# A change to a kernel

A Trainium2 kernel in raw Bass for eight cores. Each change is traced through the code before it is run; then its result is given, and at the end why.

## The reference

~~~python
import numpy as np
import jax
import jax.numpy as jnp
def _softmax(x, axis=-1):
    return jax.nn.softmax(x, axis=axis)
def _gelu(x):
    return jax.nn.gelu(x, approximate=True)
def _silu(x):
    return jax.nn.silu(x)
def _sigmoid(x):
    return jax.nn.sigmoid(x)
def _layernorm(x, axis=-1, eps=1e-5):
    m = jnp.mean(x, axis=axis, keepdims=True)
    v = jnp.var(x, axis=axis, keepdims=True)
    return (x - m) / jnp.sqrt(v + eps)
def _scatter_add(tgt, idx, src, axis=0):
    return tgt.at[idx].add(src)
def _segment_sum(src, seg, n):
    return jax.ops.segment_sum(src, seg, n)
kernel_name = 'mk_prb_d1_jaxref_2048_fada21'
def setup_inputs(seed: int = 0):
    np.random.seed(seed)
    _w = jnp.asarray
    def _L0_attn_setup():
        import jax, jax.numpy as jnp
        import numpy as np
        H = 2048
        I = 4096
        N = 128
        HEADS = 64
        P = 64
        K = 4
        CHUNK = 256
        DT_MIN, DT_MAX = (0.0, 100.0)
        EPS = 1e-05
        def segsum(x):
            T = x.shape[-1]
            cs = jnp.cumsum(x, axis=-1)
            d = cs[..., :, None] - cs[..., None, :]
            mask = jnp.tril(jnp.ones((T, T), dtype=bool))
            return jnp.where(mask, d, -jnp.inf)
        key = jax.random.key(seed)
        ks = jax.random.split(key, 8)
        return {'hidden_states': jax.random.normal(ks[0], (2, 4096, H), jnp.float32), 'in_proj_w': jax.random.normal(ks[1], (2 * (I + N) + HEADS, H), jnp.float32) * 0.02, 'conv_w': jax.random.normal(ks[2], (I + 2 * N, 1, K), jnp.float32) * 0.2, 'conv_b': jax.random.normal(ks[3], (I + 2 * N,), jnp.float32) * 0.02, 'dt_bias': jax.random.uniform(ks[4], (HEADS,), jnp.float32), 'A_log': jnp.log(jax.random.uniform(ks[5], (HEADS,), jnp.float32, 1.0, 16.0)), 'D': jnp.ones((HEADS,), jnp.float32), 'norm_w': jnp.ones((I,), jnp.float32), 'out_proj_w': jax.random.normal(ks[6], (H, I), jnp.float32) * 0.02}
    _L0_attn_in = _L0_attn_setup()
    def _L0_ffn_setup():
        import jax, jax.numpy as jnp
        import numpy as np
        D = 2048
        H_TOTAL = 8192
        E = 8
        K = 2
        HE = H_TOTAL // E
        B, S = (2, 2048)
        key = jax.random.key(seed)
        ks = jax.random.split(key, 8)
        scale_up = 1.0 / np.sqrt(D)
        scale_dn = 1.0 / np.sqrt(HE)
        return {'x': jax.random.normal(ks[0], (B, S, D), dtype=jnp.float32), 'Wg1': jax.random.normal(ks[1], (E, D), dtype=jnp.float32) * 0.02, 'Wg2': jax.random.normal(ks[2], (E, E), dtype=jnp.float32) * 0.2, 'Wup': jax.random.uniform(ks[3], (E, HE, D), dtype=jnp.float32, minval=-scale_up, maxval=scale_up), 'bup': jax.random.uniform(ks[4], (E, HE), dtype=jnp.float32, minval=-scale_up, maxval=scale_up), 'Wdown': jax.random.uniform(ks[5], (E, D, HE), dtype=jnp.float32, minval=-scale_dn, maxval=scale_dn), 'bdown': jax.random.uniform(ks[6], (E, D), dtype=jnp.float32, minval=-scale_dn, maxval=scale_dn)}
    _L0_ffn_in = _L0_ffn_setup()
    _d = {
        "L0_attn_hidden_states": _L0_attn_in["hidden_states"],
        "L0_attn_in_proj_w": _L0_attn_in["in_proj_w"],
        "L0_attn_conv_w": _L0_attn_in["conv_w"],
        "L0_attn_conv_b": _L0_attn_in["conv_b"],
        "L0_attn_dt_bias": _L0_attn_in["dt_bias"],
        "L0_attn_A_log": _L0_attn_in["A_log"],
        "L0_attn_D": _L0_attn_in["D"],
        "L0_attn_norm_w": _L0_attn_in["norm_w"],
        "L0_attn_out_proj_w": _L0_attn_in["out_proj_w"],
        "L0_ffn_Wg1": _L0_ffn_in["Wg1"],
        "L0_ffn_Wg2": _L0_ffn_in["Wg2"],
        "L0_ffn_Wup": _L0_ffn_in["Wup"],
        "L0_ffn_bup": _L0_ffn_in["bup"],
        "L0_ffn_Wdown": _L0_ffn_in["Wdown"],
        "L0_ffn_bdown": _L0_ffn_in["bdown"],
    }
    _x0 = _d["L0_attn_hidden_states"]
    _d["L0_attn_hidden_states"] = jax.random.normal(jax.random.fold_in(jax.random.key(seed), 1), (8, 2048, 2048), dtype=_x0.dtype)
    del _x0
    return _d
def reference(L0_attn_hidden_states, L0_attn_in_proj_w, L0_attn_conv_w, L0_attn_conv_b, L0_attn_dt_bias, L0_attn_A_log, L0_attn_D, L0_attn_norm_w, L0_attn_out_proj_w, L0_ffn_Wg1, L0_ffn_Wg2, L0_ffn_Wup, L0_ffn_bup, L0_ffn_Wdown, L0_ffn_bdown):
    def _L0_attn_ref(hidden_states, in_proj_w, conv_w, conv_b, dt_bias, A_log, D, norm_w, out_proj_w):
        import jax, jax.numpy as jnp
        import numpy as np
        H = 2048
        I = 4096
        N = 128
        HEADS = 64
        P = 64
        K = 4
        CHUNK = 256
        DT_MIN, DT_MAX = (0.0, 100.0)
        EPS = 1e-05
        def segsum(x):
            T = x.shape[-1]
            cs = jnp.cumsum(x, axis=-1)
            d = cs[..., :, None] - cs[..., None, :]
            mask = jnp.tril(jnp.ones((T, T), dtype=bool))
            return jnp.where(mask, d, -jnp.inf)
        b, l, _ = hidden_states.shape
        zxbcdt = hidden_states @ in_proj_w.T
        z, xBC, dt = jnp.split(zxbcdt, [I, I + (I + 2 * N)], axis=-1)
        conv = jax.lax.conv_general_dilated(xBC.transpose(0, 2, 1), conv_w, (1,), [(K - 1, 0)], dimension_numbers=('NCH', 'OIH', 'NCH'), feature_group_count=I + 2 * N)
        xBC = jax.nn.silu((conv + conv_b[None, :, None]).transpose(0, 2, 1))
        x, B, C = jnp.split(xBC, [I, I + N], axis=-1)
        A = -jnp.exp(A_log)
        dt = jnp.clip(jax.nn.softplus(dt + dt_bias), DT_MIN, DT_MAX)
        X = x.reshape(b, l, HEADS, P) * dt[..., None]
        Adt = dt * A
        c = l // CHUNK
        Xc = X.reshape(b, c, CHUNK, HEADS, P)
        Bc = B.reshape(b, c, CHUNK, N)
        Cc = C.reshape(b, c, CHUNK, N)
        Ac = Adt.reshape(b, c, CHUNK, HEADS).transpose(0, 3, 1, 2)
        A_cum = jnp.cumsum(Ac, axis=-1)
        L = jnp.exp(segsum(Ac))
        Y_diag = jnp.einsum('bcln,bcsn,bhcls,bcshp->bclhp', Cc, Bc, L, Xc)
        decay_states = jnp.exp(A_cum[..., -1:] - A_cum)
        states = jnp.einsum('bcln,bhcl,bclhp->bchpn', Bc, decay_states, Xc)
        states = jnp.concatenate([jnp.zeros_like(states[:, :1]), states], axis=1)
        chunk_A = jnp.pad(A_cum[..., -1], ((0, 0), (0, 0), (1, 0)))
        decay_chunk = jnp.exp(segsum(chunk_A))
        new_states = jnp.einsum('bhzc,bchpn->bzhpn', decay_chunk, states)
        prev_states = new_states[:, :-1]
        Y_off = jnp.einsum('bcln,bchpn,bhcl->bclhp', Cc, prev_states, jnp.exp(A_cum))
        y = (Y_diag + Y_off).reshape(b, l, HEADS, P)
        y = y + x.reshape(b, l, HEADS, P) * D[None, None, :, None]
        y = y.reshape(b, l, I)
        yf = y.astype(jnp.float32)
        yf = yf * jax.lax.rsqrt(jnp.mean(yf * yf, axis=-1, keepdims=True) + EPS)
        yf = yf * jax.nn.silu(z.astype(jnp.float32))
        y = (norm_w * yf).astype(hidden_states.dtype)
        return y @ out_proj_w.T
    def _L0_ffn_ref(x, Wg1, Wg2, Wup, bup, Wdown, bdown):
        import jax, jax.numpy as jnp
        import numpy as np
        D = 2048
        H_TOTAL = 8192
        E = 8
        K = 2
        HE = H_TOTAL // E
        B, S = (2, 2048)
        Bd, Sd, Dd = x.shape
        T = Bd * Sd
        xt = x.reshape(T, Dd)
        logits = jnp.tanh(xt @ Wg1.T) @ Wg2.T
        _, top_idx = jax.lax.top_k(logits, K)
        top_logits = jnp.take_along_axis(logits, top_idx, axis=1)
        top_scores = jax.nn.softmax(top_logits.astype(jnp.float32), axis=1).astype(logits.dtype)
        rows = jnp.arange(T)[:, None]
        scores = jnp.zeros_like(logits).at[rows, top_idx].set(top_scores)
        up = jnp.einsum('td,ehd->teh', xt, Wup) + bup
        h = jax.nn.silu(up)
        down = jnp.einsum('teh,eoh->teo', h, Wdown) + bdown
        out = jnp.einsum('te,teo->to', scores, down)
        return out.reshape(Bd, Sd, Dd)
    x = L0_attn_hidden_states
    xn = _layernorm(x, axis=-1)
    x = x + _L0_attn_ref(xn, L0_attn_in_proj_w, L0_attn_conv_w, L0_attn_conv_b, L0_attn_dt_bias, L0_attn_A_log, L0_attn_D, L0_attn_norm_w, L0_attn_out_proj_w) + _L0_ffn_ref(xn, L0_ffn_Wg1, L0_ffn_Wg2, L0_ffn_Wup, L0_ffn_bup, L0_ffn_Wdown, L0_ffn_bdown)
    return x
~~~

## The kernel

This version passes the check below. Parts that the changes do not touch are left out, as marked.

~~~python
import contextlib
import numpy as np
import concourse.bass as bass
import concourse.mybir as mybir
from concourse.bass_utils import run_bass_kernel_spmd
F32 = mybir.dt.float32
BF16 = mybir.dt.bfloat16
I32 = mybir.dt.int32
AF = mybir.ActivationFunctionType
ALU = mybir.AluOpType
AX = mybir.AxisListType
T = 2048
# ... lines 13 to 19 left out
CH = 128
NCH = T // CH
EXP = 8
HE = 1024
KT = D // 128
NTT = T // 128
HT = T // 2
# ... lines 27 to 30 left out
WROW = KT * HE
NHALF = 68
FAR = 1e6
C_DESC, C_KEEP, C_THR, C_EP1, C_BIO, C_ONE = 0, 128, 256, 272, 280, 320
C_T16, C_PIX, C_CL1, C_LOM, C_IOM, C_N = 328, 344, 345, 346, 347, 475
class Count:
    def __init__(self, *names):
        self.n = len(names)
        self.at = {name: k + 1 for k, name in enumerate(names)}
    def __call__(self, i, name):
        return i * self.n + self.at[name]
class Kernel:
# ... lines 43 to 45 left out
    def sem(self, name):
        return self.stack.enter_context(self.nc.semaphore(name))
# ... lines 48 to 51 left out
    def sb(self, name, shape, dt, scope=None, side=None):
        st = scope if scope is not None else self.stack
        if side is None:
            return st.enter_context(self.nc.sbuf_tensor(name, list(shape), dt))
        return st.enter_context(self.nc.sbuf_tensor(name, list(shape), dt, side=side))
    def build(self):
        nc = self.nc
        self.x_h = self.din("x", [T, D])
        self.wz_h = self.din("wz", [8, 128, KT * 512])
# ... lines 61 to 79 left out
        self.negHE_h = self.din("negHE", [24, 8 * CH])
        self.one3_h = self.din("one3", [3, CH])
# ... lines 82 to 84 left out
        self.xg_h = self.dint("xg", [32, 2, 128, 8 * 128], BF16)
        self.scoh_h = self.dint("scoh", [128, 128], BF16)
        self.csA_h = self.dint("csA", [NCH, 3, NH, CH], BF16)
        self.csB_h = self.dint("csB", [NCH, NH, 3, CH], BF16)
# ... lines 89 to 92 left out
        self.wob_h = self.dint("wob", [3, 128, 32 * 512], BF16)
        self.ygt_h = self.dint("ygt", [NCH, 128, I4], BF16)
        self.idf = self.sb("idf_s", [128, 128], F32)
        self.id16 = self.sb("id16", [128, 128], BF16)
        self.tril = self.sb("tril_s", [128, 128], F32)
        self.cconst = self.sb("cconst", [128, 2], F32)
        self.epsc = self.cconst[:, 0:1]
        self.onec = self.cconst[:, 1:2]
        self.sli = self.sb("sli", [128, 32], I32)
        self.wts = self.sb("wts", [128, 32], F32)
        self.eqT = self.sb("eqT", [16, NBLK], BF16)
        self.bup = self.sb("bup16", [16, HE], BF16)
        self.wi = self.sb("wi", [128, NBLK], I32)
# ... lines 106 to 109 left out
        self.pall = self.stack.enter_context(nc.psum_tensor("psumAll", [128, 4096], F32))
        self.pb = [self.pall[:, i * 512:(i + 1) * 512] for i in range(8)]
        self.s_wz = [self.sem(f"wz_loaded{b}") for b in range(2)]
# ... lines 113 to 122 left out
        self.wz = [self.early[:, b * KT * 512:(b + 1) * KT * 512] for b in range(2)]
# ... lines 124 to 134 left out
        self.ya0, self.yb0 = [self.late[:, I4 + b * D:I4 + (b + 1) * D] for b in range(2)]
# ... lines 136 to 150 left out
        self.gg = [carve(256, True) for b in range(2)]
# ... lines 152 to 167 left out
        self.s_x = [self.sem(f"xc_loaded{b}") for b in range(2)]
        self.s_zl = [self.sem(f"z_loaded{b}") for b in range(3)]
        self.s_hd = [self.sem(f"hd_loaded{b}") for b in range(2)]
        self.s_xst = [self.sem(f"x_stored{b}") for b in range(2)]
# ... lines 172 to 181 left out
        fs, c = divmod(k, NCH)
# ... lines 183 to 186 left out
        fs, c = divmod(k, NCH)
# ... lines 188 to 190 left out
        fs, cq = divmod(g, 4)
# ... lines 192 to 196 left out
        fs, c = divmod(k, NCH)
# ... lines 198 to 200 left out
    def gather_rows(self, e, last, t, ya, yb):
        b = t % 2
        for y, sem, c in ((ya, self.s_ya[b], t), (yb, self.s_yb[b], NTT + t)):
            e.indirect_dma_start(y, None, self.ys_h,
                                 bass.IndirectOffsetOnAxis(self.sli[:, c:c + 1], 0),
                                 bounds_check=last, oob_is_err=False).then_inc(sem, 16)
    def load_h(self, e, b):
        e.dma_start(self.hd[b % 2], self.ht_h[b]).then_inc(self.s_hd[b % 2], 16)
    def phase1(self):
# ... lines 210 to 216 left out
        wz, s_wz = self.wz, self.s_wz
# ... lines 218 to 226 left out
        s_x = [self.sem(f"x_loaded{b}") for b in range(3)]
# ... lines 228 to 243 left out
        s_zm = self.sem("za_matmul")
# ... lines 245 to 345 left out
        def scalar(e):
            def lnexp(t):
                e.wait_ge(s_st, t + 1)
                e.activation(lnst[:, t * 8 + 2:t * 8 + 3], lnst[:, t * 8 + 1:t * 8 + 2], AF.Ln,
                             bias=epsc[:, :]).then_inc(s_ln, 1)
                e.wait_ge(s_ln, t + 1)
                e.activation(lnst[:, t * 8 + 3:t * 8 + 4], lnst[:, t * 8 + 2:t * 8 + 3], AF.Exp,
                             scale=-0.5).then_inc(s_rs, 1)
            def apply(t):
# ... lines 355 to 357 left out
                e.activation(xnf[t % 2][:, :], xt[t % 3][:, :], AF.Identity,
                             scale=lnst[:, t * 8 + 3:t * 8 + 4],
                             bias=lnst[:, t * 8 + 4:t * 8 + 5]).then_inc(s_ap, 1)
# ... lines 361 to 441 left out
    def phase2(self):
        nc, pb, pall = self.nc, self.pb, self.pall
# ... lines 444 to 447 left out
        cacc = [self.sb(f"cacc{b}", [128, HT], F32, st) for b in range(2)]
        xs = [self.sb(f"xs{b}", [128, HT], BF16, st) for b in range(2)]
        xgst = [self.sb(f"xgst{b}", [128, HT], BF16, st) for b in range(2)]
# ... lines 451 to 490 left out
        s_set = self.sem("p2_set")
# ... lines 492 to 498 left out
        s_xst = self.s_xst
        s_r = self.sem("route_dve")
        s_ra = self.sem("route_act")
# ... lines 502 to 570 left out
        users = [job for n in range(NHALF) for job in mid(n) + post(n) if job[0] != "u"]
# ... lines 572 to 585 left out
        def set_user_before(n):
            for m in range(n - 1, -1, -1):
                if conv_set(m) == conv_set(n):
                    return m
# ... lines 590 to 595 stand in the diff
        def sync(e):
            e.dma_start(convw[:, :], self.convw_h).then_inc(s_k, 16)
# ... lines 598 to 610 left out
            for n in range(NHALF):
                j, hf = divmod(n, 2)
# ... lines 613 to 619 stand in the diff
                    e.dma_start(self.scoh_h, scoT).then_inc(s_sco, 16)
                if n == 16:
                    e.wait_ge(s_ra, ra(0, "ds"))
# ... lines 623 to 633 left out
                if n == PRE:
# ... lines 635 to 645 left out
                    for b in range(2):
                        e.wait_ge(s_xst[b], 16 * 4)
# ... lines 648 to 712 left out
        def tensor(e):
# ... lines 714 to 804 left out
            for n in range(NHALF):
                j, hf = divmod(n, 2)
# ... lines 807 to 827 left out
        def scalar(e):
            def tap3(n):
# ... lines 830 to 833 left out
                e.activation(cacc[n % 2][:, :], half_psum(n), AF.Copy,
                             scale=convw[:, j * 4 + 3:j * 4 + 4]).then_inc(s_ct, 1)
            def silu(n):
# ... lines 837 to 840 left out
                dst = self.bct[:, n * HT:(n + 1) * HT] if n < 4 else xs[n % 2][:, :]
                e.activation(dst, cacc[n % 2][:, :], AF.Silu, bias=convb[:, j:j + 1]
                             ).then_inc(s_xs, 1)
            def evict(n):
                i = tr_index(n)
                e.wait_ge(s_tr, i + 1)
                if n < 2:
# ... lines 848 to 856 stand in the diff
                dst = self.csA_h if name[0] == "A" else self.csB_h
                nb_ = int(name[1])
                for c2 in range(2):
                    for i3 in range(3):
                        src = spl[b][c2 * 64:(c2 + 1) * 64, i3 * 512:(i3 + 1) * 512].rearrange(
                            "h (r l) -> h r l", r=4)
                        rows = dst[8 * nb_ + c2:8 * nb_ + 8:2]
# ... lines 864 to 888 left out
            e.activation(l1, l1p, AF.Tanh).then_inc(s_ra, 1)
            e.wait_ge(s_k, 128)
            for n in range(NHALF):
# ... lines 892 to 898 left out
                if n == 2:
                    e.activation(ab, uu, AF.Abs).then_inc(s_ra, 1)
                    e.wait_ge(s_ra, ra(0, "abs"))
                    e.activation(ab, ab, AF.Exp, scale=-1.0).then_inc(s_ra, 1)
                    e.wait_ge(s_ra, ra(0, "exp"))
                    e.wait_ge(s_set, 4)
                    e.activation(ab, ab, AF.Ln, bias=self.onec).then_inc(s_ra, 1)
                    e.activation(eA, alog, AF.Exp).then_inc(s_ra, 1)
                if n == 3:
                    e.wait_ge(s_r, r(0, "dif"))
                    e.activation(th, dif, AF.Tanh, scale=0.5).then_inc(s_ra, 1)
                if n == 10:
                    e.wait_ge(s_r, r(0, "lm"))
                    e.activation(lnd, lnd, AF.Ln).then_inc(s_ra, 1)
                if n == 17:
                    e.wait_ge(s_r, r(0, "dsx"))
                    e.activation(by_group(ea), from_heads(csS), AF.Exp).then_inc(s_ra, 1)
                    e.activation(by_group(gx), from_heads(clS), AF.Exp).then_inc(s_ra, 1)
                    e.activation(dsx, dsx, AF.Exp).then_inc(s_ra, 1)
                for job in post(n):
                    run(job)
# ... lines 920 to 928 stand in the diff
                e.wait_ge(s_r, r(0, name))
            def conv(n):
                j, hf = divmod(n, 2)
                cb, ps, hl = cacc[n % 2], half_psum(n), halo[j % 2]
                e.wait_ge(s_ct, n + 1)
                if hf == 0:
                    e.tensor_copy(hl[:, 0:3], ps[:, HT - 3:HT]).then_inc(s_hl, 1)
                for kk in (2, 1, 0):
# ... lines 937 to 939 left out
                    if hf == 1:
                        e.wait_ge(s_hl, 4 * j + s)
                        e.scalar_tensor_tensor(
                            cb[:, 0:s], hl[:, 3 - s:3], convw[:, j * 4 + kk:j * 4 + kk + 1],
                            cb[:, 0:s], ALU.mult, ALU.add).then_inc(s_hl, 1)
                    if hf == 1 and kk == 0:
                        e.wait_ge(s_hl, 4 * j + 4)
                    e.scalar_tensor_tensor(
                        cb[:, s:HT], ps[:, 0:HT - s], convw[:, j * 4 + kk:j * 4 + kk + 1],
                        cb[:, s:HT], ALU.mult, ALU.add).then_inc(s_cd, 1)
# ... lines 950 to 970 left out
            def top_two():
# ... lines 972 to 978 left out
                e.tensor_tensor(v, ge, cst[:, C_DESC:C_DESC + 128], ALU.mult).then_inc(s_r, 1)
# ... lines 980 to 1069 left out
            def slot_blocks():
                bio = cst[:, C_BIO:C_BIO + NBLK + 1]
                e.tensor_scalar(sdiv, slf, 1.0 / 128, None, ALU.mult).then_inc(s_r, 1)
# ... lines 1073 to 1082 left out
                e.tensor_scalar(vals[:, :, 0:NBLK], oh39, cst[:, C_PIX:C_PIX + 1], None,
                                ALU.mult).then_inc(s_r, 1)
# ... lines 1085 to 1103 left out
            def expert_bias():
# ... lines 1105 to 1110 left out
                e.scalar_tensor_tensor(self.bup[:, :], buph, cst[0:16, C_LOM:C_LOM + 1], bupf,
                                       ALU.mult, ALU.add).then_inc(s_r, 1)
            def step_sizes():
                e.wait_ge(s_ra, ra(0, "eA"))
# ... lines 1115 to 1118 left out
                e.scalar_tensor_tensor(heads(aa), heads(dt), -1.0, bm(eA, NCH),
                                       ALU.mult, ALU.mult).then_inc(s_r, 1)
                e.tensor_scalar(lnd, dt, 1e-37, None, ALU.max).then_inc(s_r, 1)
            e.memset(ones16, 1.0).then_inc(s_set, 1)
            e.memset(onesf[:, :], 1.0).then_inc(s_set, 1)
            e.memset(self.epsc, EPS_RMS).then_inc(s_set, 1)
            e.memset(self.onec, 1.0).then_inc(s_set, 1)
            def copy_sum(name, dst):
                e.wait_ge(s_rp, rp(0, name))
                e.tensor_copy(dst, pb[7][:, :]).then_inc(s_r, 1)
            def gate_u(u):
                b, h = divmod(u, 2)
# ... lines 1131 to 1133 left out
                e.scalar_tensor_tensor(h16[b % 2][:, h * 512:(h + 1) * 512], ut[h], 1.0,
                                       pb[5 + h][:, :], ALU.add, ALU.mult).then_inc(s_uh, 1)
            e.wait_ge(s_k, 128)
            logits_in()
            for n in range(NHALF):
# ... lines 1139 to 1168 left out
                if n == 18:
                    e.wait_ge(s_ra, ra(0, "ds"))
# ... lines 1171 to 1183 left out
    def phase3(self):
        nc, pb, pall = self.nc, self.pb, self.pall
        st = contextlib.ExitStack()
        btok = self.btok
        ea, gg, w16, dl, dr, xc = self.ea, self.gg, self.w16, self.dl, self.dr, self.xc
        hd, z16, zt, y, sq = self.hd, self.z16, self.zt, self.y, self.sq
        s_dl, s_dr, s_x, s_zl, s_hd = self.s_dl, self.s_dr, self.s_x, self.s_zl, self.s_hd
        wz = [self.late, self.sb("wzs1", [128, KT * 512], BF16, st)]
        dfx = [self.sb(f"dfx{b}", [128, 512], BF16, st) for b in range(2)]
        P32 = self.sb("P32", [128, 512], F32, st)
        P16 = [self.sb(f"P16_{b}", [128, 512], BF16, st) for b in range(2)]
        Gm = self.sb("Gm", [128, NCH * CH], BF16, st)
        XD = [self.sb(f"XD{b}", [128, 512], BF16, st) for b in range(2)]
        yst = [self.sb(f"yst{b}", [128, 512], BF16, st) for b in range(4)]
        ygs = [self.sb(f"ygs{b}", [128, 512], BF16, st) for b in range(3)]
        Mt = [self.sb(f"Mt{b}", [128, 1024], BF16, st) for b in range(3)]
        Xd = [self.sb(f"Xd{b}", [128, 512], BF16, st) for b in range(2)]
        yg = [self.sb(f"yg{b}", [128, 512], BF16, st) for b in range(2)]
# ... lines 1202 to 1208 stand in the diff
        s_zt = self.sem("z_tanh")
        s_zs = self.sem("z_gated")
        s_yo = self.sem("yoff_matmul")
        s_st = self.sem("state_matmul")
        s_yd = self.sem("ydiag_matmul")
# ... lines 1214 to 1216 left out
        s_df = self.sem("skip_factors")
        s_xD = self.sem("XD_done")
        s_pg = self.sem("state_decayed")
        s_pa = self.sem("state_added")
        s_p16 = self.sem("state_cast")
        s_y = self.sem("y_done")
        s_yg = self.sem("y_gated")
# ... lines 1224 to 1226 left out
        s_ygst = [self.sem(f"ygT_stored{b}") for b in range(3)]
# ... lines 1228 to 1237 stand in the diff
            if k < NZ0:
                w = NZ0 - D0
                return range(DQ * (k - D0) // w, DQ * (k - D0 + 1) // w)
            w = D1 - NZ0
            return range(DQ + (NDU - DQ) * (k - NZ0) // w,
                         DQ + (NDU - DQ) * (k - NZ0 + 1) // w)
# ... lines 1244 to 1246 left out
        def n_state(k):
            return (k // NCH) * (NCH - 1) + k % NCH
# ... lines 1249 to 1252 left out
        def hq(x, k):
            fs, c = divmod(k, NCH)
            return x[fs % 2][:, c * 8:c * 8 + 8].unsqueeze(2).broadcast_to([128, 8, PP])
        def hq4(x, k):
            fs, c = divmod(k, NCH)
            return x[fs % 2][:, c * 8:c * 8 + 8].rearrange("p (j h) -> p j h", j=4).unsqueeze(
                3).broadcast_to([128, 4, 2, PP])
        def bth(x):
# ... lines 1261 to 1267 stand in the diff
            ring += [("d", n) for n in d1 + d2]
            if k >= 1:
                ring.append(("t", k - 1))
        ring.append(("t", NI - 1))
# ... lines 1272 to 1282 left out
        def sync(e):
            def store_y(k):
                fs, c = divmod(k, NCH)
                e.wait_ge(s_ye, 4 * (k + 1))
                e.dma_start(self.ygt_h[c, :, fs * 512:(fs + 1) * 512], ygs[k % 3][:, :]
                            ).then_inc(s_ygst[k % 3], 16)
            def store_rows(n):
                b, u = divmod(n, 4)
                e.wait_ge(s_de, n + 1)
                e.dma_start(self.ys_h[b * 128:(b + 1) * 128, u * 512:(u + 1) * 512],
                            yst[n % 4][:, :]).then_inc(s_ys[n % 4], 16)
            for b in range(2):
                e.wait_ge(self.s_xst[b], 16 * 32)
            for k in range(NI):
                fs, c = divmod(k, NCH)
                if k % 4 == 0 and k + 4 < NI:
                    if k >= 4:
                        e.wait_ge(s_yd, k)
# ... lines 1301 to 1305 left out
                if k + 2 < NZ0:
                    if k >= 1:
                        e.wait_ge(s_yg, k)
# ... lines 1309 to 1315 left out
                if k == D1:
                    store_rows(NDU - 1)
                if k >= 2:
                    store_y(k - 2)
                if k == LATE:
                    e.wait_ge(s_zm, 5 * NCH)
                    for b in range(3):
                        e.wait_ge(s_ygst[b], 16 * len(range(b, 7 * NCH + 1, 3)))
                    e.dma_start(self.ygc0, self.ygt_h[0]).then_inc(self.s_ygc[0], 16)
            store_y(NI - 2)
            store_y(NI - 1)
            for b in range(3):
                e.wait_ge(s_ygst[b], 16 * len(range(b, NI, 3)))
            for b in range(4):
                e.wait_ge(s_ys[b], 16 * (NDU // 4))
        def pool(e):
            row = e.alloc_register("last_expert_row3")
# ... lines 1333 to 1361 stand in the diff
                        e.wait_ge(s_dn, n)
# ... lines 1363 to 1366 left out
                if k % NCH == 0 and 3 <= k // NCH <= 6:
                    fs = k // NCH + 1
                    e.wait_ge(s_zm, NCH * (fs - 3))
                    e.dma_start(wz[fs % 2][:, :], self.wz_h[fs]).then_inc(self.s_wz[fs % 2], 16)
                if 40 <= k < 112 and k % 3 == 0:
                    n = (k - 40) // 3
                    o, q = divmod(n, 8)
# ... lines 1374 to 1389 stand in the diff
                    e.wait_ge(s_gm, c)
                e.matmul(pb[0][:, 0:128], self.bct[:, c * CH:(c + 1) * CH],
                         self.bct[:, T + c * CH:T + (c + 1) * CH],
                         start=True, stop=True).then_inc(s_g, 1)
            def decay(k):
                e.wait_ge(s_dl[k % 4], 16 * (k // 4 + 1))
                e.wait_ge(s_dr[k % 3], 16 * (k // 3 + 1))
                if k >= 1:
                    e.wait_ge(s_ex, k)
# ... lines 1399 to 1401 left out
                m.then_inc(s_dm, 1)
            def zgroup(k):
                fs, c = divmod(k, NCH)
                n = k - NZ0
                e.wait_ge(self.s_wz[fs % 2], 16 * (fs // 2 + 1))
# ... lines 1407 to 1412 left out
                m.then_inc(s_zm, 1)
            def yoff(k):
                c = k % NCH
                i = n_off(k)
                e.wait_ge(s_p16, i + 1)
# ... lines 1418 to 1429 left out
            def ydiag(k):
                e.wait_ge(s_m, k + 1)
                e.wait_ge(s_x[(k // 4) % 2], 16 * (k // 8 + 1))
                e.wait_ge(s_xD, k + 1)
# ... lines 1434 to 1455 left out
            def ygt(k):
                e.wait_ge(s_yg, k + 1)
# ... lines 1458 to 1467 left out
            for k in range(NI):
# ... lines 1469 to 1481 left out
                if NZ0 <= k + 1 < NI:
# ... lines 1483 to 1487 left out
            ygt(NI - 1)
        def scalar(e):
            def tanh_z(k):
                n = k - NZ0
                e.wait_ge(s_zm, n + 1)
                if n >= 2:
                    e.wait_ge(s_zs, n - 1)
                e.activation(zt[n % 2], pb[0][:, :], AF.Tanh, scale=0.5
                             ).then_inc(s_zt, 1)
            def square(k):
# ... lines 1498 to 1500 left out
                    e.wait_ge(s_sq, k)
# ... lines 1502 to 1508 stand in the diff
            def cast(k):
                i = n_state(k)
                e.wait_ge(s_pa, i + 1)
                if i >= 2:
                    e.wait_ge(s_yo, i - 1)
                e.activation(P16[i % 2][:, :], P32[:, :], AF.Copy).then_inc(s_p16, 1)
            def evict_down(n):
                e.wait_ge(s_dn, n + 1)
                if n >= 4:
                    e.wait_ge(s_ys[n % 4], 16 * (n // 4))
                e.activation(yst[n % 4][:, :], ring_bank(("d", n))[:, :], AF.Copy, scale=0.5
                             ).then_inc(s_de, 1)
            def evict_ygt(k):
# ... lines 1522 to 1528 left out
                for j in range(4):
                    e.activation(ygs[k % 3][:, j * 128:(j + 1) * 128],
                                 pv[:, j * 128:(j + 1) * 128], AF.Copy,
                                 scale=self.nwcol[:, fs * 4 + j:fs * 4 + j + 1]
                                 ).then_inc(s_ye, 1)
            dexp(0)
            for k in range(NI):
                d1, d2 = first_downs(k)
                if k == 1:
                    for b in range(2):
                        e.wait_ge(self.s_xst[b], 16 * 32)
# ... lines 1540 to 1543 left out
                if k + 3 < NI:
# ... lines 1545 to 1555 left out
            evict_ygt(NI - 1)
        def vector(e):
            def skip_factors(fs):
                if fs == 0:
                    e.wait_ge(self.s_dc, 16)
                if fs >= 2:
                    e.wait_ge(s_xD, NCH * (fs - 1))
# ... lines 1563 to 1572 stand in the diff
                                ALU.mult).then_inc(s_gm, 1)
            def mask(k):
                c = k % NCH
# ... lines 1576 to 1583 stand in the diff
                e.wait_ge(self.s_cst[(k // NCH) % 2], 48 * (k // (2 * NCH) + 1))
                if i >= 2:
                    e.wait_ge(s_st, i - 1)
                e.tensor_tensor(Xd[i % 2][:, :].rearrange("p (j h q) -> p j h q", j=4, h=2),
                                x_item(k).rearrange("p j (h q) -> p j h q", h=2),
                                hq4(w16, k), ALU.mult).then_inc(s_xd, 1)
            def gate_z(k):
                n = k - NZ0
                e.wait_ge(s_zt, n + 1)
                e.wait_ge(s_yg, k - 2)
                e.scalar_tensor_tensor(z16[k % 3], zt[n % 2], 1.0, pb[0][:, :],
                                       ALU.add, ALU.mult).then_inc(s_zs, 1)
            def scale_off(k):
                i = n_off(k)
                e.wait_ge(s_yo, i + 1)
                if k >= 2:
                    e.wait_ge(s_sq, k - 1)
# ... lines 1601 to 1606 stand in the diff
                if k % NCH >= 1:
                    e.wait_ge(s_pg, n_decay(k) + 1)
                    e.tensor_tensor(P32[:, :], P32[:, :], pb[4][:, :], ALU.add
                                    ).then_inc(s_pa, 1)
                else:
                    if i >= 1:
                        e.wait_ge(s_p16, i)
                    e.tensor_copy(P32[:, :], pb[4][:, :]).then_inc(s_pa, 1)
            def add_y(k):
                yb = y[k % 2]
                e.wait_ge(s_yd, k + 1)
# ... lines 1618 to 1620 left out
                else:
                    if k >= 2:
                        e.wait_ge(s_sq, k - 1)
                        e.wait_ge(s_yg, k - 1)
                    e.tensor_copy(yb, pb[5][:, :]).then_inc(s_y, 1)
            def gate_y(k):
# ... lines 1627 to 1630 left out
                    e.wait_ge(s_zl[k % 3], 16 * (k // 3 + 1))
                if k >= 2:
# ... lines 1633 to 1652 stand in the diff
                    gram_mask(k + 1)
                if c < NCH - 1:
                    add_state(k)
                if k + 1 < NI and (k + 1) % NCH < NCH - 1:
                    xdec(k + 1)
                add_y(k)
# ... lines 1659 to 1664 stand in the diff
            block.tensor(tensor)
            block.vector(vector)
# ... lines 1667 to 1670 left out
    def phase4(self):
# ... lines 1672 to 1674 left out
        ygc = [self.ygc0, self.sb("ygc1", [128, I4], BF16, st)[:, :], self.bct[:, :]]
        acc = [self.sb(f"acc{b}", [128, D], F32, st) for b in range(3)]
        ya = [self.ya0, self.sb("ya1", [128, D], BF16, st)[:, :]]
        yb = [self.yb0, self.sb("yb1", [128, D], BF16, st)[:, :]]
# ... lines 1679 to 1684 left out
        s_ra = self.sem("rms_act")
        s_yg, s_ya, s_yb = self.s_ygc, self.s_ya, self.s_yb
        s_x = [self.sem(f"xres_loaded{b}") for b in range(3)]
# ... lines 1688 to 1690 left out
        s_om = self.sem("out_matmul")
# ... lines 1692 to 1700 left out
        def sync(e):
            def load(t):
                e.wait_ge(s_om, place[(t - 3, 3)] + 1)
                e.dma_start(ygc[t % 3], self.ygt_h[t]).then_inc(s_yg[t % 3], 16)
# ... lines 1705 to 1715 stand in the diff
            for t in range(NTT):
                e.wait_ge(s_of, place[(t, 3)] + 1)
# ... lines 1718 to 1723 left out
        def pool(e):
# ... lines 1725 to 1727 left out
            def rows(t):
                if t >= 2:
                    e.wait_ge(s_ad, 2 * (t - 1))
                self.gather_rows(e, last, t, ya[t % 2], yb[t % 2])
# ... lines 1732 to 1745 stand in the diff
                ab = acc[t % 3]
                e.wait_ge(s_x[t % 3], 16 * (t // 3 + 1))
# ... lines 1748 to 1754 left out
                e.scalar_tensor_tensor(ab[:, :], ya[b], self.wts[:, t:t + 1], ab[:, :],
                                       ALU.mult, ALU.add).then_inc(s_ad, 1)
                e.wait_ge(s_yb[b], 16 * (t // 2 + 1))
                e.wait_ge(s_ad, 2 * t + 1)
                e.scalar_tensor_tensor(ab[:, :], yb[b], self.wts[:, NTT + t:NTT + t + 1],
                                       ab[:, :], ALU.mult, ALU.add).then_inc(s_ad, 1)
            def final(n):
                t, s = order[n]
                sl = slice(s * 512, (s + 1) * 512)
                e.wait_ge(s_om, n + 1)
                e.wait_ge(s_ad, 2 * t + 2)
                e.scalar_tensor_tensor(acc[t % 3][:, sl], pb[n % 4][:, :], rst[:, t:t + 1],
                                       acc[t % 3][:, sl], ALU.mult, ALU.add).then_inc(s_of, 1)
            e.tensor_reduce(rst[:, :], self.ss[:, :].rearrange("p (c q) -> p c q", q=8), AX.X,
# ... lines 1769 to 1778 stand in the diff
                final(n)
                final(n + 1)
                if t + 1 < NTT:
                    prep(t + 1)
                final(n + 2)
                final(n + 3)
        def tensor(e):
            def bias(t):
                for s in range(4):
                    if t >= 1:
                        e.wait_ge(s_be, 4 * (t - 1) + s + 1)
                    e.matmul(pb[4 + s][:, :], scoT[:, t * 128:(t + 1) * 128],
                             bdn16[:, s * 512:(s + 1) * 512], start=True, stop=True
                             ).then_inc(s_bm, 1)
            for n, (t, s) in enumerate(order):
                if t >= 2 and s == (3 if t == 2 else 1) and t + 1 < NTT:
                    bias(t + 1)
                e.wait_ge(s_yg[t % 3], 16 * (t // 3 + 1))
# ... lines 1797 to 1800 left out
                for j in range(32):
                    m = e.matmul(pb[n % 4][:, :], ygc[t % 3][:, j * 128:(j + 1) * 128],
# ... lines 1803 to 1813 stand in the diff
            block.scalar(scalar)
# ... lines 1815 to 1817 left out
def shared_weights(inputs):
# ... lines 1819 to 1823 left out
    w["wz"] = asc(win[:, :I4].reshape(KT, 128, 8, 512).transpose(2, 1, 0, 3)
# ... lines 1825 to 1886 left out
~~~

## The check

Each version is built for the chip and then run in the instruction-level simulator with its race detector on. The run must end, and the outputs must be finite and agree with the reference within bounds. A version can fail by a data race, a semaphore race, a deadlock, NaN or inf, wrong values, a read of memory that it has not written, or a refusal by the build. The simulator fills memory that was never written with NaN and refuses most reads of bytes that still belong to an earlier tile.

## Change 1, to the kernel above

~~~diff
--- before.py
+++ after.py
@@ -590,6 +590,10 @@
             return None
         def conv_bank(n, b2):
             return (0, 2, 5)[conv_set(n)] + b2
+        def x_out(x):
+            if x == 63:
+                return cacc[0][:, :].bitcast(BF16)[:, 0:1024]
+            return xgst[x % 2][:, :]
         def half_psum(n):
             c0 = conv_bank(n, 0) * 512
             return pall[:, c0:c0 + 1024]
@@ -613,7 +617,7 @@
                 if n >= 4:
                     i = n - 4
                     e.wait_ge(s_te, tr_index(n) + 1)
-                    e.dma_start(self.xg_h[j - 2, hf], xgst[i % 2][:, :]
+                    e.dma_start(self.xg_h[j - 2, hf], x_out(i)
                                 ).then_inc(s_xst[i % 2], 16)
                 if n == 3:
                     e.wait_ge(s_r, r(0, "scoT"))
@@ -848,9 +852,9 @@
                     dst = self.btok[:, n * HT:(n + 1) * HT]
                 else:
                     x = n - 4
-                    if x >= 2:
+                    if 2 <= x < 63:
                         e.wait_ge(s_xst[x % 2], 16 * (x // 2))
-                    dst = xgst[x % 2][:, :]
+                    dst = x_out(x)
                 e.activation(dst, pb[4][:, :].bitcast(BF16), AF.Copy).then_inc(s_te, 1)
             def store_split(name, b):
                 e.wait_ge(s_r, r(0, f"{name}s3"))
@@ -920,9 +924,10 @@
                 for i, name in enumerate(("A0", "A1", "B0", "B1")):
                     if n == small_at[name] + 2:
                         store_split(name, i)
+            evict(NHALF - 3)
+            evict(NHALF - 2)
             silu(NHALF - 1)
-            for n in range(NHALF - 3, NHALF):
-                evict(n)
+            evict(NHALF - 1)
         def vector(e):
             smv = self.smallS[:, :].rearrange("p (t c) -> p t c", t=NTT)
             def w(name):
@@ -1202,7 +1207,6 @@
         s_g = self.sem("g_matmul")
         s_gm = self.sem("g_masked")
         s_dm = self.sem("decay_matmul")
-        s_cl = self.sem("decay_clamped")
         s_ex = self.sem("decay_exp")
         s_m = self.sem("decay_masked")
         s_zm = self.sem("z_matmul")
@@ -1228,10 +1232,11 @@
         s_dn = self.sem("down_matmul")
         s_de = self.sem("down_evicted")
         s_ys = [self.sem(f"rows_stored{b}") for b in range(4)]
+        DT_BOUND = 128.0
         NI = 8 * NCH
         NDU = 4 * NBLK
         NZ0 = 2 * NCH
-        D0, D1, DQ = 4, 112, 45
+        D0, D1, DQ = 4, 121, 45
         def downs(k):
             if k < D0 or k >= D1:
                 return range(0)
@@ -1261,7 +1266,7 @@
             return x.rearrange("p (h q) -> p h q", h=8)
         def x_item(k):
             return xc[(k // 4) % 2].rearrange("p (j t c) -> p j t c", j=4, t=4)[:, :, k % 4, :]
-        LATE = 7 * NCH + 5
+        LATE, LATE_ROWS = 7 * NCH + 5, 7 * NCH + 12
         ring = []
         for k in range(NI):
             d1, d2 = first_downs(k)
@@ -1333,29 +1338,12 @@
             e.reg_mov(row, EXP * 128 - 1)
             slot = e.alloc_register("last_slot3")
             e.reg_mov(slot, NBLK * 128 - 1)
-            def skip_x(k):
-                fs = k // NCH
-                e.wait_ge(s_x[(k // 4) % 2], 16 * (k // 8 + 1))
-                e.wait_ge(s_df, fs + 1)
-                if k >= 2:
-                    e.wait_ge(s_yd, k - 1)
-                e.tensor_tensor(XD[k % 2][:, :].rearrange("p (j c) -> p j c", j=4), x_item(k),
-                                dfx[fs % 2][:, :].rearrange("p (j c) -> p j c", j=4), ALU.mult
-                                ).then_inc(s_xD, 1)
-            def decay_state(k):
-                e.wait_ge(s_p16, n_state(k))
-                e.tensor_tensor(bth(P32[:, :]), bth(P32[:, :]), hq(gg, k), ALU.mult
-                                ).then_inc(s_pg, 1)
             for b in range(2):
                 e.wait_ge(self.s_xst[b], 16 * 32)
-            for fs in (2, 3):
-                e.dma_start(wz[fs % 2][:, :], self.wz_h[fs]).then_inc(self.s_wz[fs % 2], 16)
-            skip_x(0)
             for k in range(NI):
-                if 1 <= k % NCH < NCH - 1:
-                    decay_state(k)
-                if k + 1 < NI:
-                    skip_x(k + 1)
+                if k in (6, 16):
+                    fs = 2 if k == 6 else 3
+                    e.dma_start(wz[fs % 2][:, :], self.wz_h[fs]).then_inc(self.s_wz[fs % 2], 16)
                 for n in downs(k):
                     b, u = divmod(n - 1, 4)
                     if n >= 1 and b + 1 < NBLK:
@@ -1374,16 +1362,16 @@
                     cols = slice(q * 2048, (q + 1) * 2048)
                     e.dma_start(self.wob_h[o, :, cols], self.wo_h[1 + o, :, cols]
                                 ).then_inc(self.s_wob[o], 16)
-                if k == LATE:
-                    e.wait_ge(s_zm, 5 * NCH)
-                    for b in range(4):
-                        e.wait_ge(s_ys[b], 16 * (NDU // 4))
-                    self.gather_rows(e, slot, 0, self.ya0, self.yb0)
                 if k == D1:
                     e.wait_ge(s_dn, NDU)
                     for h in range(2):
                         e.dma_start(self.wbuf[h][:, :], self.wo_h[0, :, h * 8192:(h + 1) * 8192]
                                     ).then_inc(self.s_wo[0], 16)
+                if k == LATE_ROWS:
+                    e.wait_ge(s_zm, 5 * NCH)
+                    for b in range(4):
+                        e.wait_ge(s_ys[b], 16 * (NDU // 4))
+                    self.gather_rows(e, slot, 0, self.ya0, self.yb0)
         def tensor(e):
             def gram(c):
                 if c >= 1:
@@ -1502,7 +1490,7 @@
                 e.activation(sq, y[k % 2], AF.Square,
                              accum_out=self.ss[:, c * 8 + fs:c * 8 + fs + 1]).then_inc(s_sq, 1)
             def dexp(k):
-                e.wait_ge(s_cl, k + 1)
+                e.wait_ge(s_dm, k + 1)
                 if k >= 3:
                     e.wait_ge(s_yd, k - 2)
                 e.activation(Mt[k % 3][:, :], pall[:, 512:1536], AF.Exp).then_inc(s_ex, 1)
@@ -1563,10 +1551,15 @@
                 e.tensor_copy(bth(dfx[fs % 2][:, :]),
                               self.dcol[:, fs * 8:fs * 8 + 8].unsqueeze(2).broadcast_to(
                                   [128, 8, PP])).then_inc(s_df, 1)
-            def clamp(k):
-                e.wait_ge(s_dm, k + 1)
-                e.tensor_scalar(pall[:, 512:1536], pall[:, 512:1536], 4.7, None, ALU.min
-                                ).then_inc(s_cl, 1)
+            def skip_x(k):
+                fs = k // NCH
+                e.wait_ge(s_x[(k // 4) % 2], 16 * (k // 8 + 1))
+                e.wait_ge(s_df, fs + 1)
+                if k >= 2:
+                    e.wait_ge(s_yd, k - 1)
+                e.tensor_tensor(XD[k % 2][:, :].rearrange("p (j c) -> p j c", j=4), x_item(k),
+                                dfx[fs % 2][:, :].rearrange("p (j c) -> p j c", j=4), ALU.mult
+                                ).then_inc(s_xD, 1)
             def gram_mask(c):
                 e.wait_ge(s_g, c + 1)
                 e.tensor_tensor(Gm[:, c * CH:(c + 1) * CH], pb[0][:, 0:128], self.tril[:, :],
@@ -1576,8 +1569,9 @@
                 mt = Mt[k % 3][:, :].rearrange("p (h l) -> p h l", h=8)
                 e.wait_ge(s_ex, k + 1)
                 e.wait_ge(s_gm, min(k, NCH - 1) + 1)
-                e.tensor_tensor(mt, mt, Gm[:, c * CH:(c + 1) * CH].unsqueeze(1)
-                                .broadcast_to([128, 8, CH]), ALU.mult).then_inc(s_m, 1)
+                e.scalar_tensor_tensor(mt, mt, DT_BOUND, Gm[:, c * CH:(c + 1) * CH].unsqueeze(1)
+                                       .broadcast_to([128, 8, CH]), ALU.min, ALU.mult
+                                       ).then_inc(s_m, 1)
             def xdec(k):
                 i = n_state(k)
                 e.wait_ge(s_x[(k // 4) % 2], 16 * (k // 8 + 1))
@@ -1601,6 +1595,10 @@
                     e.wait_ge(s_yg, k - 1)
                 e.tensor_tensor(bth(y[k % 2]), bth(pb[3][:, :]), hq(ea, k), ALU.mult
                                 ).then_inc(s_e1, 1)
+            def decay_state(k):
+                e.wait_ge(s_p16, n_state(k))
+                e.tensor_tensor(bth(P32[:, :]), bth(P32[:, :]), hq(gg, k), ALU.mult
+                                ).then_inc(s_pg, 1)
             def add_state(k):
                 i = n_state(k)
                 e.wait_ge(s_st, i + 1)
@@ -1633,20 +1631,20 @@
                     e.wait_ge(s_yt, k - 1)
                 e.tensor_tensor(yg[k % 2][:, :], y[k % 2], z16[k % 3], ALU.mult
                                 ).then_inc(s_yg, 1)
-            clamp(0)
             gram_mask(0)
             xdec(0)
             skip_factors(0)
+            skip_x(0)
             mask(0)
             e.wait_ge(self.s_nw, 16)
             e.tensor_scalar(self.nwcol[:, 8:32], self.nwcol[:, 8:32], 0.5, None, ALU.mult
                             ).then_inc(s_nwh, 1)
             for k in range(NI):
                 c = k % NCH
-                if k + 1 < NI:
-                    clamp(k + 1)
                 if k >= NZ0:
                     gate_z(k)
+                if 1 <= c < NCH - 1:
+                    decay_state(k)
                 if c >= 1:
                     scale_off(k)
                 if k + 1 < NCH:
@@ -1659,6 +1657,8 @@
                 gate_y(k)
                 if c == NCH - 2 and k + 2 < NI:
                     skip_factors(k // NCH + 1)
+                if k + 1 < NI:
+                    skip_x(k + 1)
                 if k + 1 < NI:
                     mask(k + 1)
         with nc.Block() as block:
@@ -1705,11 +1705,11 @@
                 e.wait_ge(s_ost[t % 3], 16 * (t // 3))
                 e.dma_start(acc[t % 3][:, :], self.x_h[t * 128:(t + 1) * 128, :]
                             ).then_inc(s_x[t % 3], 16)
-            e.dma_start(ygc[1], self.ygt_h[1]).then_inc(s_yg[1], 16)
             e.dma_start(scoT.rearrange("e (t c) -> e t c", t=NTT),
                         self.scoh_h.rearrange("(t e) c -> e t c", t=NTT)).then_inc(s_sc, 16)
+            e.dma_start(ygc[1], self.ygt_h[1]).then_inc(s_yg[1], 16)
+            e.dma_start(ygc[2], self.ygt_h[2]).then_inc(s_yg[2], 16)
             e.dma_start(acc[0][:, :], self.x_h[0:128, :]).then_inc(s_x[0], 16)
-            e.dma_start(ygc[2], self.ygt_h[2]).then_inc(s_yg[2], 16)
             for t in range(1, 3):
                 e.dma_start(acc[t][:, :], self.x_h[t * 128:(t + 1) * 128, :]
                             ).then_inc(s_x[t], 16)
@@ -1732,14 +1732,19 @@
             for t in range(1, NTT):
                 rows(t)
         def scalar(e):
-            for o in range(3):
+            def load_wo(o):
                 e.wait_ge(self.s_wob[o], 16 * 8)
                 e.dma_start(wo[1 + o][:, :], self.wob_h[o]).then_inc(self.s_wo[1 + o], 16)
+            load_wo(0)
             e.wait_ge(s_rs, 1)
             e.activation(rst[:, :], rst[:, :], AF.Ln, scale=1.0 / I4, bias=self.epsc
                          ).then_inc(s_ra, 1)
             e.wait_ge(s_ra, 1)
             e.activation(rst[:, :], rst[:, :], AF.Exp, scale=-0.5).then_inc(s_ra, 1)
+            e.wait_ge(s_om, 1)
+            load_wo(1)
+            e.wait_ge(s_om, 4)
+            load_wo(2)
         def vector(e):
             def prep(t):
                 b = t % 2
@@ -1769,10 +1774,11 @@
                             ALU.add).then_inc(s_rs, 1)
             for t in range(3):
                 prep(t)
-            e.wait_ge(s_ra, 2)
-            for s in range(4):
-                for t in range(3):
-                    final(3 * s + t)
+                if t == 0:
+                    e.wait_ge(s_ra, 2)
+                final(t)
+            for n in range(3, 12):
+                final(n)
             prep(3)
             for t in range(3, NTT):
                 n = place[(t, 0)]
@@ -1803,11 +1809,11 @@
                                  wo_block(s, j),
                                  start=(j == 0), stop=(j == 31))
                 m.then_inc(s_om, 1)
-                if n < 3:
-                    if n == 0:
+                if 1 <= n < 4:
+                    if n == 1:
                         e.wait_ge(s_sc, 16)
                         e.wait_ge(s_bd, 16)
-                    bias(n)
+                    bias(n - 1)
         with nc.Block() as block:
             block.tensor(tensor)
             block.vector(vector)
~~~

### Trace

1. Hunks in order.
   - Phase 2: `x_out(63)` is the bf16 view of `cacc[0]`. The sync store and `evict` use it, and x=63 loses its `s_xst` wait. The tail becomes evict(65), evict(66), silu(67), evict(67).
   - Phase 3 set-up: `s_cl` goes, `DT_BOUND`=128, D1 becomes 121, `LATE_ROWS`=124.
   - Pool: loses `skip_x` and `decay_state`. The wz loads move to k=6 and k=16, the row gather to k=124.
   - Scalar: `dexp` waits on `s_dm`.
   - Vector: `clamp` goes, `mask` takes a min, `skip_x` and `decay_state` arrive.
   - Phase 4: load order, `load_wo` with `s_om` waits, `final(t)` inside the prep loop, bias shifted by one matmul group.

2. `x_out`. `cacc[0]` is [128,1024] F32, so its bf16 view has 2048 columns, and the 1024 taken match `pb[4][:, :].bitcast(BF16)`. Does evict(67) overwrite `cacc[0]` while silu(66) still reads it? evict(67) waits `s_tr`, which counts the transposes of half 67. Their input is silu(67)'s output, and silu(67) follows silu(66) on a queue that the Trainium skill calls strict FIFO. The transposes' own wait is in lines left out. The conv writes of half 66 precede silu(66). The sync side at n=67 has i=63, so it reads the same view after `s_te`. Closed.

3. Tail order. evict(65) is x=61 and waits `s_xst[1]` ≥ 480, the store of x=59; evict(66) is x=62 and waits `s_xst[0]` ≥ 496, the store of x=60. Both stores follow earlier evictions. Neither eviction needs silu(67), while the transpose of half 67 reuses bank 4 after evict(66). No cycle appears.

4. `s_xst` totals. x=0..63 gives 32 increments of 16 per parity, so the waits for `16 * 32` still hold for sync, pool and scalar.

5. Exp without the clamp. decay(k) waits `s_ex` ≥ k, so banks 1 and 2 are rewritten only after dexp(k-1). dexp(k) waits `s_dm` ≥ k+1 and Mt's earlier reader through `s_yd` ≥ k-2. Banks 1 and 2 now have one writer and one reader, and order is kept.

6. Are the values kept? The old form gave exp(min(d,4.7)), at most about 110; the new one gives min(exp(d),128). Causal entries are dt·exp(negative), and dt is clipped at 100, so neither bound touches them. Above the diagonal d is positive: dt near 1 and |A| from 1 to 16 over as many as 127 steps give d above 88.7, so Exp can write inf into Mt. `ALU.min` with 128 removes it before the product with Gm, whose masked entries are 0; the product is 0, not NaN. The inf lives only in Mt between `s_ex` and `s_m`, and ydiag waits `s_m`. Outputs stay finite; a checker that rejects an intermediate inf would object here.

7. Operands of the new `mask`. It has an SBUF tensor, an immediate and an SBUF tensor broadcast along a free dimension, the form of the `scalar_tensor_tensor` call in `step_sizes`. Legal.

8. `skip_x` on vector. Vector runs skip_factors(0), skip_x(0), mask(0). dfx is awaited by `s_df` ≥ 1, x by `s_x`. For k+1=2, `s_yd` ≥ 1 frees XD[0]. At k=14, skip_factors(1) precedes skip_x(16) at k=15. At k=30, skip_factors(2) waits `s_xD` ≥ 16 and 31 are done. The last call is skip_x(127) at k=126. ydiag(k) waits `s_xD` ≥ k+1, so an xc reload behind `s_yd` also lies behind skip_x.

9. What the move loses: pool waited for both `s_xst` totals before skip_x(0), and vector prints no such wait. Can XD cover bytes of the x=61 or x=62 store? Phase 3 places XD 26624 bytes into its scope (wzs1 16384, dfx 2048, P32 2048, P16 2048, Gm 4096). xgst's place depends on phase 2 allocations in lines left out. The x=63 store sits in cacc[0], allocated ahead of xgst. No printed line shows an overlap, and none excludes one.

10. `decay_state` on vector. At k with c=1, n_state(k)-1 is cast(k-1), so `s_p16` covers P32's reader, and that cast waited `s_pa`. add_state(k) then waits `s_pg`. Can scalar before cast(k-1) need scale_off(k)? Its printed waits include `s_pa`, older `s_yo`, `s_yd`, PE's `s_dm`, `s_zm` and `s_dn`, waits for stores, and earlier vector work. No cycle shows.

11. Pool running ahead. fs=2 at k=6 goes to late, fs=3 at k=16 to wzs1, both after the `s_xst` waits; PE needs them at k=32 and 48. Pool's earlier waits are on `s_dn`, which does not need wz. At k=48, fs=4 waits `s_zm` ≥ 16, so the slot protects itself.

12. D1=121. NBLK is 39, so NDU=156, and 111 downs spread over 89 trips, at most two each. The last falls at k=120; at k=121 pool waits `s_dn` ≥ 156 before refilling wbuf, and sync runs `store_rows(155)`. At k=124 pool waits `s_zm` ≥ 80 (all of fs=6) and `s_ys` = 16·39 before the gather into late. Sync at k=117 waits for `s_zm` ≥ 80 and for y stores only through k=112, issued by k=114. Closed.

13. Phase 4. PE runs n=0, n=1, bias(0), n=2, bias(1), n=3, bias(2). bias(1) waits prep(0), which needs bias(0). Vector runs prep(0), final(0), prep(1), final(1), prep(2), final(2); final(0) needs `s_om` ≥ 1. n=3 needs wo[1], loaded first by `load_wo(0)`. n=4 reuses pb[0] after final(0). wo[2] waits `s_om` ≥ 1 and serves n=6; wo[3] waits `s_om` ≥ 4 and serves n=9. No group waits for its own successor.

14. Weighing. No certain fault is found. The riskiest new value is the transient inf in Mt, closed for the output by `ALU.min, ALU.mult`; the riskiest new access is XD by vector without the `s_xst` wait, undecided by the printed allocations. A pass is the more likely forecast, with an intermediate inf the first alternative and a race second.

Verdict before the run: it passes the check (chance of passing: 62 in 100).

### Result

The version produced NaN or inf.

~~~text
NonfiniteError: dt.float32@psumAll_set+512:[[4096, 128], [1, 1024]]_acted has 55468 nonfinite elements, 42.3187255859375%
~~~

## Trying a fix

Step 6 found it: 55468 elements, 42.3 %, are the inf that `dexp` makes from `pall[:, 512:1536]` (psumAll+512, 128 by 1024), before `mask` applies its min. The clamp must precede Exp. Step 9's lost `s_xst` guard is likely needed too, so it returns before `skip_x(0)`.

~~~diff
--- before.py
+++ after.py
@@ -1208,4 +1208,5 @@
         s_gm = self.sem("g_masked")
         s_dm = self.sem("decay_matmul")
+        s_cl = self.sem("decay_clamped")
         s_ex = self.sem("decay_exp")
         s_m = self.sem("decay_masked")
@@ -1491,5 +1492,5 @@
                              accum_out=self.ss[:, c * 8 + fs:c * 8 + fs + 1]).then_inc(s_sq, 1)
             def dexp(k):
-                e.wait_ge(s_dm, k + 1)
+                e.wait_ge(s_cl, k + 1)
                 if k >= 3:
                     e.wait_ge(s_yd, k - 2)
@@ -1561,4 +1562,8 @@
                                 dfx[fs % 2][:, :].rearrange("p (j c) -> p j c", j=4), ALU.mult
                                 ).then_inc(s_xD, 1)
+            def clamp(k):
+                e.wait_ge(s_dm, k + 1)
+                e.tensor_scalar(pall[:, 512:1536], pall[:, 512:1536], 4.7, None, ALU.min
+                                ).then_inc(s_cl, 1)
             def gram_mask(c):
                 e.wait_ge(s_g, c + 1)
@@ -1632,7 +1637,10 @@
                 e.tensor_tensor(yg[k % 2][:, :], y[k % 2], z16[k % 3], ALU.mult
                                 ).then_inc(s_yg, 1)
+            clamp(0)
             gram_mask(0)
             xdec(0)
             skip_factors(0)
+            for b in range(2):
+                e.wait_ge(self.s_xst[b], 16 * 32)
             skip_x(0)
             mask(0)
@@ -1642,4 +1650,6 @@
             for k in range(NI):
                 c = k % NCH
+                if k + 1 < NI:
+                    clamp(k + 1)
                 if k >= NZ0:
                     gate_z(k)
~~~

Exp now sees at most 4.7, so its result stays near 110 and finite. `clamp(k + 1)` stands first in the trip, as in the passing kernel, after `skip_x(k)` and `mask(k)`, so no new cycle shows. The `s_xst` totals come from phase 2 alone and are reached. A hidden race remains possible: the x=63 store from `cacc[0]` may overlap bytes that phase 3 writes early, and phase 4 has not yet been run. Chance of passing: 75 in 100.

The patched version passed the check.

The run confirms that bounding the argument before `AF.Exp` cures the inf; the patched version was not run on a chip. It takes back the removal of `clamp` from the vector queue, and the min with `DT_BOUND` in `mask` now changes nothing. The added `s_xst` waits guessed at left-out allocations, were not tested alone and may be more order than needed; `gram_mask(0)`, `xdec(0)` and `skip_factors(0)` still write before them.

## Why change 1 failed

The deciding rule comes from the message and from the check's "NaN or inf": an activation's own result must be finite, whatever the next instruction does to it. Before the change, `clamp(k)` bounded the argument at 4.7 and `s_cl` held `dexp` until it had. ln 100 is about 4.61, so that bound alters no causal entry.

On a chip, which has no such check, the outputs would likely be right: min with 128 bounds an inf, and the masked Gram entry is 0. This was not run on a chip.

The trace in hindsight. Step 6 reached the fault and dropped it. It wrote "Exp can write inf into Mt" and closed with "Outputs stay finite", leaving a checker's objection as an aside. The verdict then treated the inf as an alternative to a pass. The check lists NaN or inf as a failure alongside wrong values. With `A_log` from log 1 to log 16, inf is practically certain on every run, so step 14 should have ranked it first.

Step 9 asked about the lost `s_xst` ordering but examined only XD. P32, first written by `add_state(0)`, was not visited. In the patched version both writes follow the restored waits. Whether either overlap is real is not shown: the failing run stopped without naming one.

To carry over. When a change moves a bound from before an exponential to after it, compute the largest argument over all entries, masked ones included: this check rejects a nonfinite activation result even if the next instruction would remove it.
